# Selective-scan layer followed by spatial attention layer over batched images

A Trainium2 kernel in raw Bass, and a series of changes to it. Each change is traced through the code, then its result is given.

The kernel runs each image through a selective-scan layer and then an attention layer, as phases that keep intermediates in `dram` scratch tensors and a few weights in `keep`. Inside a phase every engine has its own instruction stream in a block, and only explicit semaphores, raised by `then_inc` and awaited by `wait_ge`, order one stream against another. In `layer0_project` the tensor engine writes projection tiles into PSUM banks 0 to 3 and the x_proj and dt products into banks 4 to 7. The scalar engine unloads tiles and evaluates Silu and the pieces of softplus, the vector engine does the four-tap convolution and the softplus arithmetic, and four sets of `views` over `u_raw` and `u_c` rotate as softplus buffers. `layer0_finish` gates the scan output, convolves it in 3 by 3 windows by quarters of the image into `acc`, multiplies by `w_out` through a three-slot `ps` ring and adds the residual.

## The inputs

The reference program's inputs, by name, type and shape:

~~~text
x: float32 [4, 192, 64, 64]
L0_conv_gn_gamma: float32 [192]
L0_conv_gn_beta: float32 [192]
L0_conv_in_proj_w: float32 [768, 192]
L0_conv_conv1d_w: float32 [384, 4]
L0_conv_conv1d_b: float32 [384]
L0_conv_x_proj_w: float32 [44, 384]
L0_conv_dt_proj_w: float32 [384, 12]
L0_conv_dt_proj_b: float32 [384]
L0_conv_A_log: float32 [384, 16]
L0_conv_Dskip: float32 [384]
L0_conv_le_w: float32 [384, 1, 3, 3]
L0_conv_out_proj_w: float32 [192, 384]
L0_conv_proj_out_w: float32 [192, 192]
L1_conv_w_qkv: float32 [576, 192]
L1_conv_b_qkv: float32 [576]
L1_conv_w_dw: float32 [576, 1, 3, 3]
L1_conv_b_dw: float32 [576]
L1_conv_w_proj: float32 [192, 192]
L1_conv_b_proj: float32 [192]
L1_conv_temperature: float32 [4, 1, 1]
~~~

## The kernel

This version passes the check below. Parts that the changes do not touch are left out, as marked.

~~~python
from contextlib import ExitStack
import concourse.bass as bass
import numpy as np
from concourse import mybir
F32 = mybir.dt.float32
F16 = mybir.dt.float16
ALU = mybir.AluOpType
ACT = mybir.ActivationFunctionType
ds = bass.ds
C = 192
H = W = 64
L = H * W
CB = 96
NCB = C // CB
DIN = 2 * C
DB = DIN // 128
NST = 16
DTR = 12
GROUP = C // 32
HEADS = 4
HD = C // HEADS
BANK = 512
NCH = L // BANK
ROWS = BANK // W
TC = 1024
NTC = L // TC
KT = L // 128
PADW = W + 2
QSCALE = 64.0
VROW = 64
SHIFT_FREE = 60.0
class Count:
    def __init__(self, sem):
        self.sem, self.n = sem, 0
    def on(self, ins, by=1):
        ins.then_inc(self.sem, by)
        self.n += by
        return self.n
# ... lines 39 to 42 left out
class Phase:
    def __init__(self, nc, name):
        self.nc, self.name, self.ctx, self.sems = nc, f"{name}{nc.next_id()}", ExitStack(), []
# ... lines 46 to 52 left out
    def sb(self, name, shape, dt=F32):
        return self.ctx.enter_context(self.nc.sbuf_tensor(f"{self.name}_{name}", shape, dt))
    def ps(self, name, shape):
        return self.ctx.enter_context(self.nc.psum_tensor(f"{self.name}_ps_{name}", shape, F32))
    def sem(self, name):
        s = self.ctx.enter_context(self.nc.semaphore(f"{self.name}_{name}"))
        self.sems.append(s)
        return s
def setup(nc, io, keep):
    with Phase(nc, "setup") as ph:
# ... lines 63 to 85 left out
        with nc.Block() as block:
            @block.sync
            def _(sp):
                for dst, src in loads:
                    sp.dma_start(dst, src).then_inc(loaded, 16)
            @block.tensor
            def _(pe):
                pe.wait_ge(loaded, 16 * len(loads))
                for m in range(DB):
                    for k in range(NCB):
                        mm = pe.matmul(comb_ps[:, m, 0:C], op_w[:, k, m * 128:(m + 1) * 128], po_w[:, k, :],
                                       start=(k == 0), stop=(k == NCB - 1))
                mm.then_inc(combined, 1)
            @block.scalar
            def _(act):
                act.wait_ge(loaded, 16 * len(loads))
                act.activation(keep["a"][:, :, :], keep["a"][:, :, :], ACT.Exp).then_inc(a_exp, 1)
            @block.vector
            def _(dve):
                dve.wait_ge(loaded, 16 * len(loads))
                dve.tensor_scalar(keep["le"][:, :, 4:5], keep["le"][:, :, 4:5], 1.0, None, ALU.add)
                dve.tensor_scalar(keep["temp"][:, 0, :], temp[:, :], 1.0 / QSCALE ** 2, None, ALU.mult)
                dve.tensor_scalar(tabs[:, :], temp[:, :], -1.0, None, ALU.mult).then_inc(tmp, 1)
                dve.wait_ge(tmp, 1)
                dve.tensor_tensor(tabs[:, :], tabs[:, :], temp[:, :], ALU.max).then_inc(tmp, 1)
                dve.wait_ge(tmp, 2)
                dve.tensor_scalar(tabs[:, :], tabs[:, :], -1.0, SHIFT_FREE, ALU.mult, ALU.add).then_inc(tmp, 1)
                dve.wait_ge(tmp, 3)
                dve.tensor_scalar(keep["temp"][:, 1, :], tabs[:, :], 0.0, None, ALU.min)
                dve.wait_ge(a_exp, 1)
                dve.tensor_scalar(keep["a"][:, :, :], keep["a"][:, :, :], -1.0, None, ALU.mult)
                dve.wait_ge(combined, 1)
                dve.tensor_copy(keep["w_out"][:, :, :], comb_ps[:, :, 0:C])
def share(i, n, total):
    return range(total * i // n, total * (i + 1) // n)
def load_image(q, dst, src, sem):
    for k in range(NCB):
        for half in range(2):
            cols = slice(half * L // 2, (half + 1) * L // 2)
            q.dma_start(dst[:, k, cols], src[:, k, cols]).then_inc(sem[2 * k + half], 16)
class GroupNorm:
    EPS = 1e-5
# ... lines 128 to 160 left out
    def vector(self, dve):
        step = Count(self.step)
        def then(ins):
            dve.wait_ge(self.step, step.on(ins))
        for k in range(NCB):
            for c in range(NCH):
                if self.x_in and c % (NCH // 2) == 0:
                    dve.wait_ge(self.x_in[2 * k + c // (NCH // 2)], 16)
                ins = dve.bn_stats(self.chunk_stats[:, k, c, :], self.x[:, k, c * BANK:(c + 1) * BANK])
        then(ins)
# ... lines 171 to 175 left out
        then(dve.tensor_tensor(self.tmp[:, :], mean, mean, ALU.mult))
        dve.tensor_tensor(self.chan[:, 1, :], self.tmp[:, :], var, ALU.add).then_inc(self.rows, 1)
        dve.wait_ge(self.rows, 1)
        dve.wait_ge(self.means, 1)
        then(dve.tensor_copy(self.grp[:, :, :], self.ps[0:CB, 0:2 * NCB].rearrange("p (a b) -> p a b", a=2)))
        gm, gsq = self.grp[:, 0, :], self.grp[:, 1, :]
        then(dve.tensor_tensor(self.std[:, :], gm, gm, ALU.mult))
        dve.scalar_tensor_tensor(self.tmp[:, :], gsq, self.EPS, self.std[:, :], ALU.add, ALU.subtract).then_inc(self.var, 1)
        dve.wait_ge(self.var, 1)
        dve.wait_ge(self.root, 1)
# ... lines 186 to 193 left out
        then(dve.tensor_tensor(self.chan[:, 1, :], self.chan[:, 1, :], var, ALU.mult))
        dve.tensor_tensor(self.chan[:, 1, :], self.chan[:, 1, :], self.tmp[:, :], ALU.add).then_inc(self.rows, 1)
        dve.wait_ge(self.rows, 2)
        dve.wait_ge(self.means, 2)
        then(dve.tensor_copy(self.tot[:, :], self.ps[0:CB, 0:2]))
        then(dve.tensor_tensor(self.std[:, 0:1], self.tot[:, 0:1], self.tot[:, 0:1], ALU.mult))
        dve.scalar_tensor_tensor(self.tmp[:, 0:1], self.tot[:, 1:2], self.EPS, self.std[:, 0:1],
                                 ALU.add, ALU.subtract).then_inc(self.var, 1)
        dve.wait_ge(self.var, 2)
        dve.wait_ge(self.root, 2)
# ... lines 204 to 210 left out
def layer0_project(nc, io, keep, dram, b):
    with Phase(nc, "l0pre") as ph:
# ... lines 213 to 226 left out
        e_ready, w_ready, ln_ready = ph.sem("e_ready"), ph.sem("w_ready"), ph.sem("ln_ready")
        tap_done, half_ready, rest_ready = ph.sem("tap_done"), ph.sem("half_ready"), ph.sem("rest_ready")
        delta_ready = ph.sem("delta_ready")
        delta_stored = [ph.sem(f"delta_stored{i}") for i in range(4)]
        u_stored, bc_stored = ph.sem("u_stored"), ph.sem("bc_stored")
        NT = 2 * DB * NCH
        NEARLY = (DB + 1) * NCH
        NQ = DB * NTC
        NSETS = 4
        views = [[t[:, r, i * TC:(i + 1) * TC] for i in range(4)] for t in (u_raw, u_c) for r in range(2)]
        conv_b, dt_b = keep["inner"][:, 0, :], keep["inner"][:, 1, :]
        conv_w = keep["inner"][:, 3:7, :]
        with nc.Block() as block:
            @block.sync
            def _(sp):
                load_image(sp, x, io["x"][ds(b, 1)].rearrange("a (k p) l -> p (a k) l", p=CB), gn.x_in)
                sp.dma_start(w_in[:, :, :], io["in_proj_t"]).then_inc(w_in_in, 16)
                for m in range(DB):
                    sp.wait_ge(u_ready, m + 1)
                    sp.dma_start(dram["u"][m], u_c[:, m, :]).then_inc(u_stored, 16)
                sp.wait_ge(dbl_ready, NCH)
                sp.dma_start(dram["bc"], dbl[DTR:, :]).then_inc(bc_stored, 16)
                for q in range(NQ):
                    m, c = divmod(q, NTC)
                    sp.wait_ge(delta_ready, q + 1)
                    sp.dma_start(dram["delta"][m][:, c * TC:(c + 1) * TC], views[q % NSETS][2]
                                 ).then_inc(delta_stored[q % NSETS], 16)
                sp.wait_ge(u_stored, 16 * DB)
                sp.wait_ge(bc_stored, 16)
                sp.wait_ge(z_stored[0], 32)
                sp.wait_ge(z_stored[1], 16)
                for s in delta_stored:
                    sp.wait_ge(s, 16 * NQ // NSETS)
            @block.tensor
            def _(pe):
                gn.tensor(pe)
                pe.wait_ge(w_in_in, 16)
                pe.wait_ge(x_norm, NCB)
                def project(t):
                    m, c = divmod(t, NCH)
                    if t >= 4:
                        pe.wait_ge(tile_read, t - 3)
                    if t == NEARLY:
                        pe.wait_ge(dbl_ready, NCH)
                    for k in range(NCB):
                        mm = pe.matmul(ps[:, t % 4, :], w_in[:, k, m * 128:(m + 1) * 128],
                                       x[:, k, c * BANK:(c + 1) * BANK], start=(k == 0), stop=(k == NCB - 1))
                    mm.then_inc(tile_done, 1)
                for t in range(NEARLY):
                    project(t)
                pe.wait_ge(u_ready, DB)
                for c in range(NCH):
                    if c >= 4:
                        pe.wait_ge(dbl_ready, c - 3)
                    for k in range(DB):
                        mm = pe.matmul(ps[0:DTR + 2 * NST, 4 + c % 4, :], keep["x_proj"][:, k, :],
                                       u_c[:, k, c * BANK:(c + 1) * BANK], start=(k == 0), stop=(k == DB - 1))
                    mm.then_inc(xp_done, 1)
                pe.wait_ge(dbl_ready, NCH)
                for q in range(NQ):
                    m, chunk = divmod(q, NTC)
                    if q >= 2:
                        pe.wait_ge(dt_read, q - 1)
                    for c in range(2):
                        col = chunk * TC + c * BANK
                        mm = pe.matmul(ps[:, 4 + 2 * (q % 2) + c, :], keep["dt_proj"][:, m, :],
                                       dbl[0:DTR, col:col + BANK], start=True, stop=True)
                    mm.then_inc(dt_done, 1)
                    for t in share(q, NQ, NT - NEARLY):
                        project(NEARLY + t)
            @block.scalar
            def _(act):
                gn.scalar(act)
                def unload_u(m):
                    if m == 0:
                        act.wait_ge(pads, 1)
                    if m >= 2:
                        act.wait_ge(conv, 2 * (m - 1))
                    for c in range(NCH):
                        t = m * NCH + c
                        act.wait_ge(tile_done, t + 1)
                        src = ps[:, t % 4, :].rearrange("p (r two w) -> p r two w", two=2, w=W)
                        dst = u_raw[:, m % 2, 3 + c * BANK:3 + (c + 1) * BANK].rearrange(
                            "p (r two w) -> p r two w", two=2, w=W)
                        act.activation(dst[:, :, 0, :], src[:, :, 0, :], ACT.Copy)
                        act.activation(dst[:, :, 1, :], src[:, :, 1, ::-1], ACT.Copy).then_inc(tile_read, 1)
                def silu_u(m):
                    act.wait_ge(conv, 2 * (m + 1))
                    act.activation(u_c[:, m, :], u_c[:, m, :], ACT.Silu, bias=conv_b[:, m:m + 1]).then_inc(u_ready, 1)
                def silu_z(t):
                    m, c = t // NCH - DB, t % NCH
                    if m >= 2 and c == 0:
                        act.wait_ge(z_stored[m % 2], 16)
                    act.wait_ge(tile_done, t + 1)
                    act.activation(z_s[:, m % 2, c * BANK:(c + 1) * BANK], ps[:, t % 4, :], ACT.Silu).then_inc(tile_read, 1)
                    if c == NCH - 1:
                        act.wait_ge(tile_read, t + 1)
                        act.dma_start(dram["z"][m], z_s[:, m % 2, :]).then_inc(z_stored[m % 2], 16)
                unload_u(0)
                unload_u(1)
                silu_u(0)
                unload_u(2)
                silu_u(1)
                for t in range(DB * NCH, NEARLY):
                    silu_z(t)
                silu_u(2)
                def softplus_front(q):
                    m, buf = q // NTC, views[q % NSETS]
                    v = ps[:, 4 + 2 * (q % 2):6 + 2 * (q % 2), :].rearrange("p a b -> p (a b)")
                    act.wait_ge(dt_done, q + 1)
                    if q >= NSETS:
                        act.wait_ge(delta_ready, q - NSETS + 1)
                        act.wait_ge(delta_stored[q % NSETS], 16 * (q // NSETS))
                    elif q == 2:
                        act.wait_ge(u_stored, 16 * DB)
                    act.activation(buf[0], v, ACT.Abs, bias=dt_b[:, m:m + 1]).then_inc(dt_abs, 1)
                    act.activation(buf[3], v, ACT.Relu, bias=dt_b[:, m:m + 1]).then_inc(dt_read, 1)
                    act.wait_ge(dt_abs, q + 1)
                    act.activation(buf[0], buf[0], ACT.Exp, scale=-1.0).then_inc(e_ready, 1)
                def softplus_ln(q):
                    buf = views[q % NSETS]
                    act.wait_ge(w_ready, q + 1)
                    act.activation(buf[2], buf[1], ACT.Ln).then_inc(ln_ready, 1)
                for q in range(NQ + 1):
                    if q < NQ:
                        softplus_front(q)
                    if q >= 1:
                        softplus_ln(q - 1)
                    if q < NQ:
                        for t in share(q, NQ, NT - NEARLY):
                            silu_z(NEARLY + t)
            @block.vector
            def _(dve):
                dve.memset(u_raw[:, :, 0:3], 0.0).then_inc(pads, 1)
                gn.vector(dve)
                for k in range(NCB):
                    dve.tensor_scalar(x[:, k, :], x[:, k, :], gn.scale[:, k:k + 1], gn.shift[:, k:k + 1],
                                      ALU.mult, ALU.add).then_inc(x_norm, 1)
                tap = Count(tap_done)
                for m in range(DB):
                    order = [(k, half) for half in range(2) for k in range(4)]
                    last = {}
                    for k, half in order if m == 0 else sorted(order):
                        lo = half * L // 2
                        dst = u_c[:, m, lo:lo + L // 2]
                        src = u_raw[:, m % 2, lo + k:lo + k + L // 2]
                        w = conv_w[:, k, m:m + 1]
                        if k == 0:
                            dve.wait_ge(tile_read, NCH * m + NCH // 2 * (half + 1))
                            ins = dve.tensor_scalar(dst, src, w, None, ALU.mult)
                        else:
                            dve.wait_ge(tap_done, last[half])
                            ins = dve.scalar_tensor_tensor(dst, src, w, dst, ALU.mult, ALU.add)
                        if k < 3:
                            last[half] = tap.on(ins)
                        else:
                            ins.then_inc(conv, 1)
                for c in range(NCH):
                    dve.wait_ge(xp_done, c + 1)
                    dve.tensor_copy(dbl[:, c * BANK:(c + 1) * BANK], ps[0:DTR + 2 * NST, 4 + c % 4, :]).then_inc(dbl_ready, 1)
                def add_one(q):
                    buf = views[q % NSETS]
                    dve.wait_ge(e_ready, q + 1)
                    dve.tensor_scalar(buf[1], buf[0], 1.0, None, ALU.add).then_inc(w_ready, 1)
                def correct(q):
                    buf = views[q % NSETS]
                    dve.wait_ge(w_ready, q + 1)
                    dve.scalar_tensor_tensor(buf[0], buf[1], -1.0, buf[0], ALU.add, ALU.subtract).then_inc(half_ready, 1)
                    dve.wait_ge(half_ready, q + 1)
                    dve.wait_ge(dt_read, q + 1)
                    dve.tensor_tensor(buf[3], buf[3], buf[0], ALU.subtract).then_inc(rest_ready, 1)
                def finish(q):
                    buf = views[q % NSETS]
                    dve.wait_ge(rest_ready, q + 1)
                    dve.wait_ge(ln_ready, q + 1)
                    dve.tensor_tensor(buf[2], buf[2], buf[3], ALU.add).then_inc(delta_ready, 1)
                for q in range(NQ + 1):
                    if q < NQ:
                        add_one(q)
                    if q >= 1:
                        finish(q - 1)
                    if q < NQ:
                        correct(q)
class Attention:
    def __init__(self, ph, keep, dram, b, units, s_bufs, o_bufs):
        self.keep, self.units, self.steps = keep, units, len(units) * KT
        self.s_bufs, self.o_bufs = s_bufs, o_bufs
        self.order = list(dict.fromkeys(h for h, _ in units))
        self.kv_bufs, self.q_bufs = min(2, len(self.order)), min(2, len(units))
        if not units:
            return
        pick = lambda name: dram[name][ds(b, 1)]
        self.dq = pick("q").rearrange("a s c l -> (a s) c l")
        self.dk = pick("k").rearrange("a s c l -> (a s) c l")
        self.dv = pick("v").rearrange("a h p t c -> (a h) p t c")
# ... lines 422 to 455 left out
    def store(self, sp, i):
# ... lines 457 to 459 left out
        for half in range(2):
            sp.dma_start(self.do[rows, ds(col + half * BANK, BANK)],
                         self.o[half * VROW:half * VROW + HD, buf, :]).then_inc(self.stored[buf], 16)
            sp.dma_start(self.dden[h:h + 1, ds(col + half * BANK, BANK)],
                         self.o[half * VROW + HD:half * VROW + HD + 1, buf, :]).then_inc(self.stored[buf], 16)
    def end(self, sp):
        for buf in range(self.o_bufs if self.units else 0):
            sp.wait_ge(self.stored[buf], 64 * len(range(buf, len(self.units), self.o_bufs)))
    def ones_beside_v(self, pool):
        if self.units:
# ... lines 470 to 527 left out
def scan_alone(nc, keep, dram):
    with Phase(nc, "scan") as ph:
        NS = NST * DB
        ALL = NS * NTC
        R = 3
# ... lines 533 to 543 left out
        YS = 4
# ... lines 545 to 573 left out
            def _(sp):
                load_chunk(sp, 0, 0)
                load_bc(sp, 0)
                for m in range(1, DB):
                    load_chunk(sp, 0, m)
                for a in range(1, NST * NTC):
                    load_bc(sp, a)
                    j, n = divmod(a, NST)
                    if n == R + 1 and j >= 1:
                        for m in range(DB):
                            store_y(sp, (j - 1) * DB + m)
                    if n == R + 2 and j + 1 < NTC:
                        for m in range(DB):
                            load_chunk(sp, j + 1, m)
                for m in range(DB):
                    store_y(sp, (NTC - 1) * DB + m)
                for m in range(DB):
                    sp.wait_ge(y_stored[m], 16 * NTC)
            @block.tensor
            def _(pe):
                pe.wait_ge(prepared, 1)
                for s in range(ALL):
                    j, n, m, _ = split(s)
                    i = j * DB + m
                    if n == 0:
                        pe.wait_ge(chunk_in[j % 2][m], 32 * (j // 2 + 1))
                        if i >= YS:
                            pe.wait_ge(y_ready, i - YS + 1)
                        for c in range(0, TC, BANK):
                            pe.matmul(sums[:, i % YS, c:c + BANK], skip[:, m, :], u[:, j % 2, m, c:c + BANK],
                                      start=True, stop=False)
                    pe.wait_ge(hc_ready, s + 1)
                    for c in range(0, TC, BANK):
                        mm = pe.matmul(sums[:, i % YS, c:c + BANK], keep["ident"][:, :], hc[:, s % R, c:c + BANK],
                                       start=False, stop=(n == NST - 1))
                    mm.then_inc(summed, 1)
            @block.scalar
            def _(act):
                def decay(s):
                    j, n, m, _ = split(s)
                    if n == 0:
                        act.wait_ge(chunk_in[j % 2][m], 32 * (j // 2 + 1))
                    act.activation(da[:, s % R, :], delta[:, j % 2, m, :], ACT.Exp,
                                   scale=keep["a"][:, m, n:n + 1]).then_inc(da_ready, 1)
                for s in range(R):
                    decay(s)
                act.wait_ge(prepared, 1)
                for s in range(ALL):
                    j, n, m, _ = split(s)
                    col, i = s % NS, j * DB + m
                    act.wait_ge(h_ready, s + 1)
                    act.activation(carry[:, col:col + 1], h[:, s % R, TC - 1:TC], ACT.Copy).then_inc(carried, 1)
                    if s + R < ALL:
                        decay(s + R)
                    if n == NST - 1:
                        act.wait_ge(summed, s + 1)
                        if j >= 1:
                            act.wait_ge(y_stored[m], 16 * j)
                        act.activation(y[:, m, :], sums[:, i % YS, :], ACT.Copy).then_inc(y_ready, 1)
# ... lines 633 to 675 left out
def scan_and_attend(nc, keep, dram, b, scan, units):
    with Phase(nc, "mix") as ph:
        att = Attention(ph, keep, dram, b, units, *((2, 1) if scan else (3, 2)))
        NS = NST * DB
        ALL = NS * NTC
        PIECES = TC // BANK
        NG, NU = att.steps, len(units)
        chunk_in = [[ph.sem(f"chunk_in{i}_{m}") for m in range(DB)] for i in range(2)]
        y_stored = [ph.sem(f"y_stored{i}") for i in range(2)]
        BCS = 3
# ... lines 686 to 702 left out
        def place(q):
            s, i = divmod(q, PIECES)
            return s, slice(i * BANK, (i + 1) * BANK)
# ... lines 706 to 724 left out
        with nc.Block(no_gpsimd_drain=True) as block:
            @block.sync
            def _(sp):
# ... lines 728 to 752 left out
                if scan:
                    for i in range(2):
                        sp.wait_ge(y_stored[i], 16 * DB * len(range(i, NTC, 2)))
                att.end(sp)
            @block.tensor
            def _(pe):
                for g in range(NG):
                    att.tensor(pe, g)
            @block.scalar
            def _(act):
                def decay(s):
                    j, n, m, _ = split(s)
                    if n == 0:
                        act.wait_ge(chunk_in[j % 2][m], 32 * (j // 2 + 1))
                    if s >= 3:
                        act.wait_ge(h_ready, (s - 2) * PIECES)
                    act.activation(da[:, s % 3, :], delta[:, j % 2, m, :], ACT.Exp,
                                   scale=keep["a"][:, m, n:n + 1]).then_inc(da_ready, 1)
# ... lines 771 to 784 left out
            def _(pool):
                att.ones_beside_v(pool)
                if not scan:
                    return
                for q in range(ALL * PIECES):
                    s, cols = place(q)
                    j, n, m, _ = split(s)
                    pool.wait_ge(hc_ready, q + 1)
                    if n == 0:
                        pool.wait_ge(y_init, DB * j + m + 1)
                    else:
                        pool.wait_ge(y_done, q + 1 - DB * PIECES)
                    pool.tensor_tensor(y[:, j % 2, m, cols], y[:, j % 2, m, cols], hc[:, s % 3, cols],
                                       ALU.add).then_inc(y_done, 1)
            @block.vector
            def _(dve):
# ... lines 801 to 827 left out
                def recur(q):
# ... lines 829 to 836 left out
                    dve.tensor_tensor_scan(h[:, q % 3, :], da[:, s % 3, cols], h[:, q % 3, :], carry[:, col:col + 1],
                                           ALU.mult, ALU.add).then_inc(h_ready, 1)
                def keep_last(q):
                    col = place(q)[0] % NS
# ... lines 841 to 861 left out
def layer0_finish(nc, io, keep, dram, x, b, units):
    with Phase(nc, "l0post") as ph:
# ... lines 864 to 873 left out
        QROWS = TC // W
        PER = TC // BANK
        NT = NTC * NCB * PER
# ... lines 877 to 881 left out
        with nc.Block(no_gpsimd_drain=True) as block:
            @block.sync
            def _(sp):
                for m in range(DB):
                    for half in range(2):
                        cols = slice(half * L // 2, (half + 1) * L // 2)
                        if m >= 1:
                            sp.wait_ge(gated, 2 * (2 * (m - 1) + half + 1))
                        sp.dma_start(y_in[:, cols], dram["y"][m][:, cols]).then_inc(yz_in[half], 16)
                        sp.dma_start(z_in[:, cols], dram["z"][m][:, cols]).then_inc(yz_in[half], 16)
                    if m == 0:
                        for i in range(min(2, len(units))):
                            att.load(sp, i)
                sp.dma_start(x[:, :, :], io["x"][ds(b, 1)].rearrange("a (k p) l -> p (a k) l", p=CB)).then_inc(x_in, 16)
                for i in range(len(units)):
                    att.store(sp, i)
                dst = dram["x1"][ds(b, 1)].rearrange("a k p l -> p (a k) l")
                for quarter in range(NTC):
                    sp.wait_ge(x1_ready, NCB * PER * (quarter + 1))
                    cols = slice(quarter * TC, (quarter + 1) * TC)
                    sp.dma_start(dst[:, :, cols], x[:, :, cols]).then_inc(stored, 16)
                sp.wait_ge(stored, 16 * NTC)
                att.end(sp)
            @block.gpsimd
            def _(pool):
                for m in range(DB):
                    pool.memset(pad[:, m, 0::PADW - 1, :], 0.0)
                    pool.memset(pad[:, m, 1:H + 1, 0::PADW - 1], 0.0).then_inc(border, 1)
                att.ones_beside_v(pool)
            @block.tensor
            def _(pe):
                for g in range(att.steps):
                    att.tensor(pe, g)
                for t in range(NT):
                    quarter, mo, _, cols = place(t)
                    pe.wait_ge(conv, max(DB * (quarter + 1), 2 * DB - 1))
                    if t >= 3:
                        pe.wait_ge(x1_ready, t - 2)
                    for k in range(DB):
                        mm = pe.matmul(ps[0:CB, t % 3, :], keep["w_out"][:, k, mo * CB:(mo + 1) * CB],
                                       acc[:, quarter % 2, k, cols], start=(k == 0), stop=(k == DB - 1))
                    mm.then_inc(tile_done, 1)
            @block.scalar
            def _(act):
                for g in range(att.steps):
                    att.scalar(act, g)
                    if (i := att.finished(g)) is not None:
                        att.read_by_scalar(act, i)
            @block.vector
            def _(dve):
                taps = Count(tap)
                def gate(m, half):
                    rows = slice(half * H // 4, (half + 1) * H // 4)
                    inner = pad[:, m, 1:H + 1, 1:W + 1].rearrange("p (r two) w -> p r two w", two=2)[:, rows]
                    yv = y_in[:, :].rearrange("p (r two w) -> p r two w", two=2, w=W)[:, rows]
                    zv = z_in[:, :].rearrange("p (r two w) -> p r two w", two=2, w=W)[:, rows]
                    dve.wait_ge(yz_in[half], 32 * (m + 1))
                    dve.tensor_tensor(inner[:, :, 0, :], yv[:, :, 0, :], zv[:, :, 0, :], ALU.mult).then_inc(gated, 1)
                    dve.tensor_tensor(inner[:, :, 1, :], yv[:, :, 1, ::-1], zv[:, :, 1, :], ALU.mult).then_inc(gated, 1)
                def convolve(places, between={}):
                    for quarter, m in places:
                        dve.wait_ge(gated, 4 * m + (2 if quarter == 0 else 4))
                        dve.wait_ge(border, m + 1)
                        if quarter >= 2:
                            dve.wait_ge(tile_done, NCB * PER * (quarter - 1))
                    last = {}
                    for k in range(9):
                        for quarter, m in places:
                            dst = acc[:, quarter % 2, m, :].rearrange("p (r w) -> p r w", w=W)
                            r = quarter * QROWS + k // 3
                            src = pad[:, m, r:r + QROWS, k % 3:k % 3 + W]
                            w = keep["le"][:, m, k:k + 1]
                            if k == 0:
                                ins = dve.tensor_scalar(dst, src, w, None, ALU.mult)
                            else:
                                dve.wait_ge(tap, last[quarter, m])
                                ins = dve.scalar_tensor_tensor(dst, src, w, dst, ALU.mult, ALU.add)
                            if k < 8:
                                last[quarter, m] = taps.on(ins)
                            else:
                                ins.then_inc(conv, 1)
                        for t in between.get(k, ()):
                            residual(t)
                def residual(t):
                    _, mo, cols, _ = place(t)
                    dve.wait_ge(tile_done, t + 1)
                    dve.tensor_tensor(x[:, mo, cols], ps[0:CB, t % 3, :], x[:, mo, cols], ALU.add).then_inc(x1_ready, 1)
                gate(0, 0)
                convolve([(0, 0)])
                gate(0, 1)
                convolve([(1, 0)])
                for m in range(1, DB):
                    gate(m, 0)
                    gate(m, 1)
                    convolve([(0, m), (1, m)])
                dve.wait_ge(x_in, 16)
                rest = [(quarter, m) for quarter in range(2, NTC) for m in range(DB)]
                QT = NCB * PER
                read = 0
                for i in range(0, len(rest), 2):
                    pair = rest[i:i + 2]
                    ahead = QT * (pair[-1][0] - 2) + 1
                    for t in range(read, ahead):
                        residual(t)
                    read = max(read, ahead)
                    done = QT * (pair[0][0] if i else 2)
                    extra = list(range(read, min(done, read + 4)))
                    convolve(pair, {4: extra[:2], 7: extra[2:]})
                    read += len(extra)
                for t in range(read, NT):
                    residual(t)
def layer1_project(nc, io, keep, dram, x, b, units):
    with Phase(nc, "l1pre") as ph:
        NB = 3 * NCB
        NQK = 2 * NCB
        NQKV = NB * NCH
        w_qkv = ph.sb("w_qkv", [CB, NCB, 3 * C])
        pad = ph.sb("pad", [CB, 2, PADW, PADW])
        qkv = ph.sb("qkv", [CB, 2, L])
        sq = ph.sb("sq", [CB, 2, TC])
        vt = ph.sb("vt", [128, 2, KT, HD])
        hi = ph.sb("hi", [CB, L], F16)
        lo = ph.sb("lo", [CB, L], F16)
# ... lines 1005 to 1021 left out
        HALF = L // 2
        PIECES = NCH if units else 0
# ... lines 1024 to 1038 left out
        AHEAD = att.steps // 8
        BESIDE = att.steps // 12
        BEHIND = (att.steps - AHEAD - (NB - 2) * BESIDE) // (NB - 2)
# ... lines 1042 to 1058 left out
        def load_piece(sp, i):
# ... lines 1060 to 1064 left out
            for h in range(HEADS):
                k, half = divmod(h, 2)
                src = dram["rden"][h:h + 1, cols].partition_broadcast(HD).rearrange("p a l -> p (a l)")
                sp.dma_start(fin_r[i % 2][half * HD:(half + 1) * HD, k, :], src).then_inc(sem, 16)
        with nc.Block(no_gpsimd_drain=True) as block:
            @block.sync
            def _(sp):
# ... lines 1072 to 1074 left out
                for j in range(NQK):
# ... lines 1076 to 1086 left out
                    for part, (src, ready) in enumerate(((hi, hi_ready), (lo, lo_ready))):
                        sp.wait_ge(ready, 2 * (j + 1))
                        sp.dma_start(dst[part, (j % NCB) * CB:(j % NCB + 1) * CB, :], src[:, :]).then_inc(parts_stored, 16)
                    if j == NQK - 2 and units:
                        att.end(sp)
# ... lines 1092 to 1098 left out
                for i in range(PIECES):
                    sp.wait_ge(tile_read, tail_tile["finish", i, NCB - 1] + 1)
                    dst = io["out"][ds(b - 1, 1)].rearrange("a (k p) l -> p (a k) l", p=CB)
                    sp.dma_start(dst[:, :, i * BANK:(i + 1) * BANK], fin_out[:, i % 2, :, :]).then_inc(out_stored[i % 2], 16)
# ... lines 1103 to 1108 left out
            def _(pool):
                for i in range(2):
                    pool.memset(pad[:, i, 0::PADW - 1, :], 0.0)
                    pool.memset(pad[:, i, 1:H + 1, 0::PADW - 1], 0.0).then_inc(border, 1)
                att.ones_beside_v(pool)
            @block.tensor
            def _(pe):
                def project(j, steps):
                    if j == 0:
                        pe.wait_ge(w_loaded, 16)
                        pe.wait_ge(x_norm, NCB)
                    for c in range(NCH):
                        t = j * NCH + c
                        if t >= 2:
                            pe.wait_ge(tile_read, t - 1)
                        for k in range(NCB):
                            mm = pe.matmul(ps[0:CB, t % 2, :], w_qkv[:, k, j * CB:(j + 1) * CB],
                                           x[:, k, c * BANK:(c + 1) * BANK], start=(k == 0), stop=(k == NCB - 1))
                        mm.then_inc(tile_done, 1)
                        for s in share(c, NCH, len(steps)):
                            att.tensor(pe, steps[s])
# ... lines 1130 to 1144 left out
                def turn_v(j, g):
                    if j == 1 and g < KT // 8:
                        pe.wait_ge(conv_half, NB)
                    else:
                        pe.wait_ge(conv, NQK + 1 + j)
                    t = tail_tile["turn", j, g]
                    pe.wait_ge(tile_read, t - 1)
                    for i in range(4):
                        col = (4 * g + i) * 128
                        mm = pe.transpose(ps[:, t % 2, i * CB:(i + 1) * CB], qkv[:, j % 2, col:col + 128],
                                          keep["ident"][0:CB, 0:CB])
                    mm.then_inc(tile_done, 1)
                def finish(i, mo):
                    t = tail_tile["finish", i, mo]
                    pe.wait_ge(scaled, i + 1)
                    pe.wait_ge(tile_read, t - 1)
                    for k in range(NCB):
                        pe.matmul(ps[0:CB, t % 2, :], keep["w_proj"][:, k, mo * CB:(mo + 1) * CB], fin_o[i % 2][:, k, :],
                                  start=(k == 0), stop=False)
                    pe.matmul(ps[0:CB, t % 2, :], keep["ident"][0:CB, 0:CB], fin_x1[i % 2][:, mo, :],
                              start=False, stop=True).then_inc(tile_done, 1)
                for what, arg in plan():
                    if what == "attend":
# ... lines 1168 to 1180 left out
            def _(act):
                def unload(j, steps):
                    if j == 0:
                        act.wait_ge(border, 2)
                    if j >= 2:
                        act.wait_ge(conv, j - 1)
                    for c in range(NCH):
                        t = j * NCH + c
                        act.wait_ge(tile_done, t + 1)
                        act.activation(pad[:, j % 2, 1 + c * ROWS:1 + (c + 1) * ROWS, 1:W + 1],
                                       ps[0:CB, t % 2, :].rearrange("p (r w) -> p r w", w=W), ACT.Identity,
# ... lines 1192 to 1318 left out
def layer1_finish(nc, io, keep, dram, b):
    with Phase(nc, "l1post") as ph:
# ... lines 1321 to 1330 left out
        PER = TC // BANK
        NT = NTC * NCB * PER
# ... lines 1333 to 1338 left out
            def _(sp):
                d = dram["den"][ds(b, 1)].rearrange("a h (t l) -> (a h t) l", l=128)
                sp.dma_start(den[:, :], d).then_inc(den_in, 16)
                for i in range(NTC):
                    cols = slice(i * TC, (i + 1) * TC)
                    sp.dma_start(o[:, :, cols], dram["o"][ds(b, 1)].rearrange("a (k p) l -> p (a k) l", p=CB)[:, :, cols]
                                 ).then_inc(o_in[i], 16)
                    sp.dma_start(x[:, :, cols], dram["x1"][ds(b, 1)].rearrange("a k p l -> p (a k) l")[:, :, cols]
                                 ).then_inc(o_in[i], 16)
                dst = io["out"][ds(b, 1)].rearrange("a (k p) l -> p (a k) l", p=CB)
                for i in range(NTC):
                    cols = slice(i * TC, (i + 1) * TC)
                    sp.wait_ge(ready, NCB * PER * (i + 1))
                    sp.dma_start(dst[:, :, cols], x[:, :, cols]).then_inc(stored, 16)
                sp.wait_ge(stored, 16 * NTC)
            @block.scalar
            def _(act):
                act.wait_ge(den_inv, 1)
                act.dma_start(dram["rden"].rearrange("h (t l) -> (h t) l", l=128), den[:, :]).then_inc(inv_stored, 16)
                act.wait_ge(inv_stored, 16)
                for i in range(NTC):
                    cols = slice(i * TC, (i + 1) * TC)
                    for h in range(HEADS):
                        k, half = divmod(h, 2)
                        src = dram["rden"][h:h + 1, cols].partition_broadcast(HD).rearrange("p a l -> p (a l)")
                        act.dma_start(r[half * HD:(half + 1) * HD, k, cols], src).then_inc(r_in[i], 16)
            @block.tensor
            def _(pe):
                for t in range(NT):
                    mo, cols = place(t)
                    pe.wait_ge(scaled, t // (NCB * PER) + 1)
                    if t >= 8:
                        pe.wait_ge(ready, t - 7)
                    for k in range(NCB):
                        mm = pe.matmul(ps[0:CB, t % 8, :], keep["w_proj"][:, k, mo * CB:(mo + 1) * CB],
                                       o[:, k, cols], start=(k == 0), stop=(k == NCB - 1))
                    mm.then_inc(tile_done, 1)
            @block.vector
            def _(dve):
                dve.wait_ge(den_in, 16)
                dve.reciprocal(den[:, :], den[:, :]).then_inc(den_inv, 1)
                def scale(i):
                    cols = slice(i * TC, (i + 1) * TC)
                    dve.wait_ge(o_in[i], 32)
                    dve.wait_ge(r_in[i], 16 * HEADS)
                    dve.tensor_tensor(o[:, :, cols], o[:, :, cols], r[:, :, cols], ALU.mult).then_inc(scaled, 1)
                scale(0)
                for i in range(NTC):
                    if i + 1 < NTC:
                        scale(i + 1)
                    for t in range(NCB * PER * i, NCB * PER * (i + 1)):
                        mo, cols = place(t)
                        dve.wait_ge(tile_done, t + 1)
                        dve.scalar_tensor_tensor(x[:, mo, cols], ps[0:CB, t % 8, :], b_proj[:, mo:mo + 1], x[:, mo, cols],
                                                 ALU.add, ALU.add).then_inc(ready, 1)
def build(nc, io):
# ... lines 1395 to 1401 left out
    dram = {k: nc.dram_tensor(f"scratch_{k}", shape, dt, kind="Internal").ap() for k, (shape, dt) in scratch.items()}
# ... lines 1403 to 1408 left out
    with ExitStack() as ctx:
        keep = {k: ctx.enter_context(nc.sbuf_tensor(f"keep_{k}", shape, F32)) for k, shape in kept.items()}
        setup(nc, io, keep)
        everything = [(h, chunk) for h in range(HEADS) for chunk in range(NTC)]
        def between(b, units0, units1):
            with nc.sbuf_tensor(f"x_between{nc.next_id()}", [CB, NCB, L], F32) as x:
# ... lines 1415 to 1457 left out
def kernel(**inputs):
# ... lines 1459 to 1462 left out
    for name, a in lay_out(inputs).items():
        a = np.ascontiguousarray(a)
        arrays[f"in_{name}"] = a
        io[name] = nc.dram_tensor(f"in_{name}", a.shape, mybir.dt.from_np(a.dtype), kind="ExternalInput").ap()
    batches = io["x"].shape[0]
    io["out"] = nc.dram_tensor("out", (batches, C, L), F32, kind="ExternalOutput").ap()
# ... lines 1469 to 1472 left out
~~~

## The check

Each version is built for the chip and then run in the instruction-level simulator with its race detector on. The run must end, and the outputs must be finite and agree with the reference within bounds. A version can fail by a data race (a PSUM bank conflict among them), a semaphore race, a deadlock, NaN or inf, wrong values, a read of memory that it has not written, or a refusal by the build. The simulator fills memory that was never written with NaN and refuses most reads of bytes that still belong to an earlier tile.

## Change 1, to the kernel above

~~~diff
--- before.py
+++ after.py
@@ -364,23 +364,20 @@
                                       ALU.mult, ALU.add).then_inc(x_norm, 1)
                 tap = Count(tap_done)
                 for m in range(DB):
-                    order = [(k, half) for half in range(2) for k in range(4)]
-                    last = {}
-                    for k, half in order if m == 0 else sorted(order):
+                    for half in range(2):
                         lo = half * L // 2
                         dst = u_c[:, m, lo:lo + L // 2]
-                        src = u_raw[:, m % 2, lo + k:lo + k + L // 2]
-                        w = conv_w[:, k, m:m + 1]
-                        if k == 0:
-                            dve.wait_ge(tile_read, NCH * m + NCH // 2 * (half + 1))
-                            ins = dve.tensor_scalar(dst, src, w, None, ALU.mult)
-                        else:
-                            dve.wait_ge(tap_done, last[half])
-                            ins = dve.scalar_tensor_tensor(dst, src, w, dst, ALU.mult, ALU.add)
-                        if k < 3:
-                            last[half] = tap.on(ins)
-                        else:
-                            ins.then_inc(conv, 1)
+                        dve.wait_ge(tile_read, NCH * m + NCH // 2 * (half + 1))
+                        for k in range(4):
+                            src = u_raw[:, m % 2, lo + k:lo + k + L // 2]
+                            w = conv_w[:, k, m:m + 1]
+                            if k == 0:
+                                ins = dve.tensor_scalar(dst, src, w, None, ALU.mult)
+                            else:
+                                ins = dve.scalar_tensor_tensor(dst, src, w, dst, ALU.mult, ALU.add)
+                            if k < 3:
+                                dve.wait_ge(tap_done, tap.on(ins))
+                        ins.then_inc(conv, 1)
                 for c in range(NCH):
                     dve.wait_ge(xp_done, c + 1)
                     dve.tensor_copy(dbl[:, c * BANK:(c + 1) * BANK], ps[0:DTR + 2 * NST, 4 + c % 4, :]).then_inc(dbl_ready, 1)
~~~

The change makes the depthwise convolution finish all four taps of one half before starting the other, waiting on `tap_done` after each of the first three taps. Two things are to be checked: whether every tap that reads `dst` waits until the tap before it has landed, and whether `conv` still reaches the counts that `silu_u` and `unload_u` await only once the halves they rely on are done.

Tap 0 writes `dst` by `dve.tensor_scalar`; taps 1 to 3 read and rewrite it by `scalar_tensor_tensor`. After taps 0, 1 and 2 stands `dve.wait_ge(tap_done, tap.on(ins))`. `Count.on` attaches the increment and returns the new total, so tap k + 1 is held until tap k has raised it. This is the semaphore that the Trainium skill (VectorE: DVE Perf Modes) asks for in a same-engine read-after-write. Only these taps raise `tap_done`, 18 times in all, and the next half writes other columns, so tap 3 needs no wait behind it.

`ins.then_inc(conv, 1)` stands after the tap loop, where `ins` is tap 3, so each `m` adds two. `silu_u(m)` awaits 2 * (m + 1), both halves of its block. `unload_u(2)` awaits 2, the two halves of block 0 that read the same `u_raw` slot. The convolution's own `tile_read` counts, 8 * m + 4 and 8 * m + 8, need the unloads up to `unload_u(m)`: blocks 0 and 1 await no `conv`, and block 2, behind `silu_u(0)`, awaits the 2 that block 0 gives. Every wait is met by earlier work.

Verdict: it passes the check.

Result: the version passed the check.

## Change 2, on top of change 1

~~~diff
--- before.py
+++ after.py
@@ -292,8 +292,9 @@
                         mm = pe.matmul(ps[:, 4 + 2 * (q % 2) + c, :], keep["dt_proj"][:, m, :],
                                        dbl[0:DTR, col:col + BANK], start=True, stop=True)
                     mm.then_inc(dt_done, 1)
-                    for t in share(q, NQ, NT - NEARLY):
-                        project(NEARLY + t)
+                    if q % 4 == 3:
+                        for t in share(q // 4, NQ // 4, NT - NEARLY):
+                            project(NEARLY + t)
             @block.scalar
             def _(act):
                 gn.scalar(act)
@@ -347,13 +348,15 @@
                     buf = views[q % NSETS]
                     act.wait_ge(w_ready, q + 1)
                     act.activation(buf[2], buf[1], ACT.Ln).then_inc(ln_ready, 1)
-                for q in range(NQ + 1):
+                for q in range(0, NQ + 2, 2):
                     if q < NQ:
                         softplus_front(q)
-                    if q >= 1:
+                        softplus_front(q + 1)
+                    if q >= 2:
+                        softplus_ln(q - 2)
                         softplus_ln(q - 1)
-                    if q < NQ:
-                        for t in share(q, NQ, NT - NEARLY):
+                    if q % 4 == 2 and q < NQ:
+                        for t in share(q // 4, NQ // 4, NT - NEARLY):
                             silu_z(NEARLY + t)
             @block.vector
             def _(dve):
@@ -397,13 +400,13 @@
                     dve.wait_ge(rest_ready, q + 1)
                     dve.wait_ge(ln_ready, q + 1)
                     dve.tensor_tensor(buf[2], buf[2], buf[3], ALU.add).then_inc(delta_ready, 1)
-                for q in range(NQ + 1):
-                    if q < NQ:
-                        add_one(q)
-                    if q >= 1:
-                        finish(q - 1)
-                    if q < NQ:
-                        correct(q)
+                for q in range(0, NQ + 2, 2):
+                    for i in (q, q + 1) if q < NQ else ():
+                        add_one(i)
+                    for i in (q - 2, q - 1) if q >= 2 else ():
+                        finish(i)
+                    for i in (q, q + 1) if q < NQ else ():
+                        correct(i)
 class Attention:
     def __init__(self, ph, keep, dram, b, units, s_bufs, o_bufs):
         self.keep, self.units, self.steps = keep, units, len(units) * KT
~~~

The change handles softplus steps in pairs on the scalar and vector engines, and issues the late `project` tiles and their `silu_z` once per four steps. Two things are to be checked: whether each `softplus_front` wait on `delta_ready` is met by a `finish` that can already run, and whether the `project` and `silu_z` batches proceed without each waiting on the other through `dt_read`, `tile_done` and `tile_read`.

`softplus_front(q)` for `q` >= 4 awaits `delta_ready` q - 3, raised by `finish(q - 4)`. In scalar turn q the two fronts therefore need `finish(q - 4)` and `finish(q - 3)`, both in vector turn q - 2. That turn starts with two `add_one` calls, fed by the fronts of scalar turn q - 2. Its `finish` calls need the logarithms issued behind the fronts of that same scalar turn, and those need `w_ready` from vector turn q - 4. All of these precede front q, so the wait is met.

`share` deals tiles 32–36, 37–41 and 42–47. They are projected after softplus steps 3, 7 and 11 and read by `silu_z` after fronts 3, 7 and 11. Step 3 awaits `dt_read` 2 from front 1, ahead of any late `silu_z`. Tiles 32 to 35 await `tile_read` 29 to 32, reached before the loop; tile 36 awaits 33, given by `silu_z(32)`. Step 6 awaits `dt_read` 5 from front 4, which follows `silu_z(36)`, whose tile was issued before step 4. Steps 7 and 11 likewise need only fronts 5 and 9, so neither engine waits on later work of the other.

Verdict: it passes the check.

Result: the version passed the check.

## Change 3, to the kernel above

~~~diff
--- before.py
+++ after.py
@@ -292,8 +292,9 @@
                         mm = pe.matmul(ps[:, 4 + 2 * (q % 2) + c, :], keep["dt_proj"][:, m, :],
                                        dbl[0:DTR, col:col + BANK], start=True, stop=True)
                     mm.then_inc(dt_done, 1)
-                    for t in share(q, NQ, NT - NEARLY):
-                        project(NEARLY + t)
+                    if q % 4 == 3:
+                        for t in share(q // 4, NQ // 4, NT - NEARLY):
+                            project(NEARLY + t)
             @block.scalar
             def _(act):
                 gn.scalar(act)
@@ -400,13 +401,13 @@
                     dve.wait_ge(rest_ready, q + 1)
                     dve.wait_ge(ln_ready, q + 1)
                     dve.tensor_tensor(buf[2], buf[2], buf[3], ALU.add).then_inc(delta_ready, 1)
-                for q in range(NQ + 1):
-                    if q < NQ:
-                        add_one(q)
-                    if q >= 1:
-                        finish(q - 1)
-                    if q < NQ:
-                        correct(q)
+                for q in range(0, NQ + 2, 2):
+                    for i in (q, q + 1) if q < NQ else ():
+                        add_one(i)
+                    for i in (q - 2, q - 1) if q >= 2 else ():
+                        finish(i)
+                    for i in (q, q + 1) if q < NQ else ():
+                        correct(i)
 class Attention:
     def __init__(self, ph, keep, dram, b, units, s_bufs, o_bufs):
         self.keep, self.units, self.steps = keep, units, len(units) * KT
~~~

The change issues the late `project` tiles once per four steps and pairs the vector engine's softplus steps, keeping the scalar engine's loop single-stepped. Two things are to be checked: whether each `tile_done` count that `silu_z` awaits is reachable without a `dt_read` from a later `softplus_front`, and whether the paired `add_one` and `finish` calls wait only on `e_ready` and `ln_ready` counts the scalar order can supply.

The scalar engine's turn 0 is `softplus_front(0)` and then `silu_z` for `share(0, NQ, NT - NEARLY)`, which is range(0, 1): `silu_z(32)`. It awaits `tile_done` 33, the increment of `project(32)`. The tensor engine now issues `project(32)` only under `if q % 4 == 3`, after the dt matmuls of step 3. Steps 0 and 1 have no `dt_read` wait, and step 2 awaits `dt_read` 1, which front 0 gives. Step 3 awaits `dt_read` 2, raised by `softplus_front(1)` in scalar turn 1, behind `silu_z(32)` on the same queue. So `silu_z(32)` needs `project(32)`, that needs step 3, that needs front 1, and front 1 needs `silu_z(32)` to leave the queue: a closed circle.

On the vector engine `add_one(0)` gets `e_ready` 1 and `add_one(1)` awaits 2, again from front 1. The paired order asks only for fronts and logarithms that single steps issue in sequence, so it forms no circle of its own. It is stopped here, however, and `finish(0)` is never reached, so the sync engine's first `delta_ready` wait stands too. The phase cannot end.

Verdict: it deadlocks.

Result: the version deadlocked.

~~~text
DeadlockException: Deadlock detected!
simulate(): machine quiescent with 24 timeline(s) still parked — deadlock:
  core 0 I-145: parked on SemWait { wait: SyncWait { sync_type: semaphore, id: 133, ant_name: Some("l0pre127_delta_ready"), wait_mode: sem_ge_imm, wait_value: Some(1), wait_reg: None }, receive_overhead_ns: 0 }
  core 0 I-28053: parked on DeviceAcquire { device: Engine { engine: Activation, component: WAIT_STAGE }, role: OTHER, parts: DeviceParts { mask: 65535, mode: 0 } }
  core 0 I-28054: parked on DeviceAcquire { device: Engine { engine: Activation, component: WAIT_STAGE }, role: OTHER, parts: DeviceParts { mask: 65535, mode: 0 } }
  core 0 I-28055: parked on DeviceAcquire { device: Engine { engine: Activation, component: WAIT_STAGE }, role: OTHER, parts: DeviceParts { mask: 65535, mode: 0 } }
[cut]
~~~

## Change 4, on top of change 2

~~~diff
--- before.py
+++ after.py
@@ -236,6 +236,8 @@
         views = [[t[:, r, i * TC:(i + 1) * TC] for i in range(4)] for t in (u_raw, u_c) for r in range(2)]
         conv_b, dt_b = keep["inner"][:, 0, :], keep["inner"][:, 1, :]
         conv_w = keep["inner"][:, 3:7, :]
+        def dt_result(q):
+            return ps[:, 4 + 2 * (q % 2):6 + 2 * (q % 2), :].rearrange("p a b -> p (a b)")
         with nc.Block() as block:
             @block.sync
             def _(sp):
@@ -287,6 +289,7 @@
                     m, chunk = divmod(q, NTC)
                     if q >= 2:
                         pe.wait_ge(dt_read, q - 1)
+                        pe.wait_ge(dt_abs, q - 1)
                     for c in range(2):
                         col = chunk * TC + c * BANK
                         mm = pe.matmul(ps[:, 4 + 2 * (q % 2) + c, :], keep["dt_proj"][:, m, :],
@@ -333,7 +336,7 @@
                 silu_u(2)
                 def softplus_front(q):
                     m, buf = q // NTC, views[q % NSETS]
-                    v = ps[:, 4 + 2 * (q % 2):6 + 2 * (q % 2), :].rearrange("p a b -> p (a b)")
+                    v = dt_result(q)
                     act.wait_ge(dt_done, q + 1)
                     if q >= NSETS:
                         act.wait_ge(delta_ready, q - NSETS + 1)
@@ -341,7 +344,6 @@
                     elif q == 2:
                         act.wait_ge(u_stored, 16 * DB)
                     act.activation(buf[0], v, ACT.Abs, bias=dt_b[:, m:m + 1]).then_inc(dt_abs, 1)
-                    act.activation(buf[3], v, ACT.Relu, bias=dt_b[:, m:m + 1]).then_inc(dt_read, 1)
                     act.wait_ge(dt_abs, q + 1)
                     act.activation(buf[0], buf[0], ACT.Exp, scale=-1.0).then_inc(e_ready, 1)
                 def softplus_ln(q):
@@ -367,23 +369,35 @@
                                       ALU.mult, ALU.add).then_inc(x_norm, 1)
                 tap = Count(tap_done)
                 for m in range(DB):
-                    for half in range(2):
+                    order = [(k, half) for half in range(2) for k in range(4)]
+                    last = {}
+                    for k, half in order if m == 0 else sorted(order):
                         lo = half * L // 2
                         dst = u_c[:, m, lo:lo + L // 2]
-                        dve.wait_ge(tile_read, NCH * m + NCH // 2 * (half + 1))
-                        for k in range(4):
-                            src = u_raw[:, m % 2, lo + k:lo + k + L // 2]
-                            w = conv_w[:, k, m:m + 1]
-                            if k == 0:
-                                ins = dve.tensor_scalar(dst, src, w, None, ALU.mult)
-                            else:
-                                ins = dve.scalar_tensor_tensor(dst, src, w, dst, ALU.mult, ALU.add)
-                            if k < 3:
-                                dve.wait_ge(tap_done, tap.on(ins))
-                        ins.then_inc(conv, 1)
+                        src = u_raw[:, m % 2, lo + k:lo + k + L // 2]
+                        w = conv_w[:, k, m:m + 1]
+                        if k == 0:
+                            dve.wait_ge(tile_read, NCH * m + NCH // 2 * (half + 1))
+                            ins = dve.tensor_scalar(dst, src, w, None, ALU.mult)
+                        else:
+                            dve.wait_ge(tap_done, last[half])
+                            ins = dve.scalar_tensor_tensor(dst, src, w, dst, ALU.mult, ALU.add)
+                        if k < 3:
+                            last[half] = tap.on(ins)
+                        else:
+                            ins.then_inc(conv, 1)
                 for c in range(NCH):
                     dve.wait_ge(xp_done, c + 1)
                     dve.tensor_copy(dbl[:, c * BANK:(c + 1) * BANK], ps[0:DTR + 2 * NST, 4 + c % 4, :]).then_inc(dbl_ready, 1)
+                def positive(q):
+                    m = q // NTC
+                    dve.wait_ge(dt_done, q + 1)
+                    if q >= NSETS:
+                        dve.wait_ge(delta_ready, q - NSETS + 1)
+                    elif q == 2:
+                        dve.wait_ge(u_stored, 16 * DB)
+                    dve.tensor_scalar(views[q % NSETS][3], dt_result(q), dt_b[:, m:m + 1], 0.0, ALU.add, ALU.max
+                                      ).then_inc(dt_read, 1)
                 def add_one(q):
                     buf = views[q % NSETS]
                     dve.wait_ge(e_ready, q + 1)
@@ -401,6 +415,8 @@
                     dve.wait_ge(ln_ready, q + 1)
                     dve.tensor_tensor(buf[2], buf[2], buf[3], ALU.add).then_inc(delta_ready, 1)
                 for q in range(0, NQ + 2, 2):
+                    for i in (q, q + 1) if q < NQ else ():
+                        positive(i)
                     for i in (q, q + 1) if q < NQ else ():
                         add_one(i)
                     for i in (q - 2, q - 1) if q >= 2 else ():
~~~

The change moves softplus's Relu to a vector-engine `positive`, adds a `dt_abs` wait before `ps` reuse, and restores the interleaved convolution taps. Two things are to be checked: whether the `ACT.Abs` read and the `positive` read of one `dt_result(q)` are kept from the same `ps` banks at once, and whether `views[q % NSETS][3]` is free of earlier readers when `positive` writes it.

`dt_result(0)` is `ps[:, 4:6, :]`, PSUM banks 4 and 5 on all partitions. The scalar engine reads it by `ACT.Abs` after `act.wait_ge(dt_done, q + 1)`. The vector engine reads it in `positive` after `dve.wait_ge(dt_done, q + 1)`. For `q` = 0 no further wait applies on either side, so one increment of `dt_done` releases both readers of the same banks. The new `pe.wait_ge(dt_abs, q - 1)` holds only the tensor engine's rewrite two steps later, and `add_one`'s wait on `e_ready` stands behind `positive`. No line orders the two reads. The Trainium skill (PSUM — Partial Sum Buffer) states that two engines on one bank and quadrant collide, reads included, and that colliding readers mostly get wrong data.

`views[q % NSETS][3]` is read last by `finish(q - 4)`, and `positive` awaits `delta_ready` q - 3 for it, raised one vector turn earlier. For the first use of the `u_c` sets it awaits `u_stored` 48. That buffer is free; the unordered pair of reads at step 0 already breaks the version.

Verdict: it fails with a data race.

Result: the version failed with a data race.

~~~text
PsumBankConflict: PSUM bank conflict (core 0): Activation READ(l0pre127_ps_ps) and the earlier DVE READ(l0pre127_ps_ps) both use PSUM bank 4, partitions 0-31, and nothing orders them: the earlier instruction is DVE instruction #84 and engine Activation is only synchronized with DVE instructions through #83. Two engines may not access one 2048-byte PSUM bank within the same 32-partition quadrant at the same time, reads included and whether or not their bytes overlap (here partitions 0-127 on DVE and 0-127 on Activation): the bank is one single-ported RAM per partition and the hardware does not arbitrate. On trn2 the NEFF runs to completion and NRT reports TRAINIUM_NC_ERROR_TYPE_PSUM_COLLISION (NRT_EXEC_COMPLETED_WITH_ERR, code 1004), a colliding read can return corrupted data and a colliding Activation or DVE write is mostly dropped; measured for every pairing of a PE write, an Activation read or write and a DVE read or write in one block, clean across quadrants and across banks. Order the two with a semaphore wait, or put them on different banks. (neuron-cc's scheduler fences such pairs, in a pass concourse does not run; Tile serializes the accesses to each PSUM bank.)
[cut]
~~~

## Change 5, on top of change 2

~~~diff
--- before.py
+++ after.py
@@ -367,20 +367,23 @@
                                       ALU.mult, ALU.add).then_inc(x_norm, 1)
                 tap = Count(tap_done)
                 for m in range(DB):
-                    for half in range(2):
+                    order = [(k, half) for half in range(2) for k in range(4)]
+                    last = {}
+                    for k, half in order if m == 0 else sorted(order):
                         lo = half * L // 2
                         dst = u_c[:, m, lo:lo + L // 2]
-                        dve.wait_ge(tile_read, NCH * m + NCH // 2 * (half + 1))
-                        for k in range(4):
-                            src = u_raw[:, m % 2, lo + k:lo + k + L // 2]
-                            w = conv_w[:, k, m:m + 1]
-                            if k == 0:
-                                ins = dve.tensor_scalar(dst, src, w, None, ALU.mult)
-                            else:
-                                ins = dve.scalar_tensor_tensor(dst, src, w, dst, ALU.mult, ALU.add)
-                            if k < 3:
-                                dve.wait_ge(tap_done, tap.on(ins))
-                        ins.then_inc(conv, 1)
+                        src = u_raw[:, m % 2, lo + k:lo + k + L // 2]
+                        w = conv_w[:, k, m:m + 1]
+                        if k == 0:
+                            dve.wait_ge(tile_read, NCH * m + NCH // 2 * (half + 1))
+                            ins = dve.tensor_scalar(dst, src, w, None, ALU.mult)
+                        else:
+                            dve.wait_ge(tap_done, last[half])
+                            ins = dve.scalar_tensor_tensor(dst, src, w, dst, ALU.mult, ALU.add)
+                        if k < 3:
+                            last[half] = tap.on(ins)
+                        else:
+                            ins.then_inc(conv, 1)
                 for c in range(NCH):
                     dve.wait_ge(xp_done, c + 1)
                     dve.tensor_copy(dbl[:, c * BANK:(c + 1) * BANK], ps[0:DTR + 2 * NST, 4 + c % 4, :]).then_inc(dbl_ready, 1)
~~~

The change interleaves the convolution's two halves tap by tap for every `m` after the first, waiting on `tap_done` just before each dependent tap. Two things are to be checked: whether `last[half]` always names the `tap_done` count of the preceding tap on the same `dst`, and whether `tile_read` and `conv` waits let `unload_u`, `silu_u` and the convolution advance in the new order.

`last` is emptied for every `m`, and `last[half] = tap.on(ins)` stores the total after each of taps 0 to 2 under that tap's own half. For `m` = 0 the list runs half 0 and then half 1, with totals 1 to 3 and 4 to 6. For `m` = 1 `sorted(order)` alternates the halves: tap 0 gives 7 and 8; tap 1 awaits 7 and 8 and gives 9 and 10; tap 2 awaits 9 and 10 and gives 11 and 12; tap 3 awaits 11 and 12. Block 2 adds six to each. Every awaited total is the previous tap on the same half of `dst`, so each read finds landed data.

In blocks 1 and 2 tap 0 of half 1 awaits `tile_read` 8 * m + 8, now ahead of tap 1 of half 0. `unload_u(1)` awaits no `conv`, so 16 is reached. `unload_u(2)` awaits `conv` 2, which block 0 alone gives, so 24 is reached. Tap 3 of each half raises `conv`, two per block; `silu_u(m)` still awaits 2 * (m + 1). `silu_u(1)` stands behind `unload_u(2)`, so the wait for `conv` 4 holds back no unload that block 1 or block 2 needs.

Verdict: it passes the check.

Result: the version passed the check.

## Change 6, on top of change 2

~~~diff
--- before.py
+++ after.py
@@ -236,6 +236,8 @@
         views = [[t[:, r, i * TC:(i + 1) * TC] for i in range(4)] for t in (u_raw, u_c) for r in range(2)]
         conv_b, dt_b = keep["inner"][:, 0, :], keep["inner"][:, 1, :]
         conv_w = keep["inner"][:, 3:7, :]
+        def dt_result(q):
+            return ps[:, 4 + 2 * (q % 2):6 + 2 * (q % 2), :].rearrange("p a b -> p (a b)")
         with nc.Block() as block:
             @block.sync
             def _(sp):
@@ -331,9 +333,9 @@
                 for t in range(DB * NCH, NEARLY):
                     silu_z(t)
                 silu_u(2)
-                def softplus_front(q):
+                def magnitude(q):
                     m, buf = q // NTC, views[q % NSETS]
-                    v = ps[:, 4 + 2 * (q % 2):6 + 2 * (q % 2), :].rearrange("p a b -> p (a b)")
+                    v = dt_result(q)
                     act.wait_ge(dt_done, q + 1)
                     if q >= NSETS:
                         act.wait_ge(delta_ready, q - NSETS + 1)
@@ -341,7 +343,8 @@
                     elif q == 2:
                         act.wait_ge(u_stored, 16 * DB)
                     act.activation(buf[0], v, ACT.Abs, bias=dt_b[:, m:m + 1]).then_inc(dt_abs, 1)
-                    act.activation(buf[3], v, ACT.Relu, bias=dt_b[:, m:m + 1]).then_inc(dt_read, 1)
+                def decay(q):
+                    buf = views[q % NSETS]
                     act.wait_ge(dt_abs, q + 1)
                     act.activation(buf[0], buf[0], ACT.Exp, scale=-1.0).then_inc(e_ready, 1)
                 def softplus_ln(q):
@@ -350,8 +353,10 @@
                     act.activation(buf[2], buf[1], ACT.Ln).then_inc(ln_ready, 1)
                 for q in range(0, NQ + 2, 2):
                     if q < NQ:
-                        softplus_front(q)
-                        softplus_front(q + 1)
+                        magnitude(q)
+                        magnitude(q + 1)
+                        decay(q)
+                        decay(q + 1)
                     if q >= 2:
                         softplus_ln(q - 2)
                         softplus_ln(q - 1)
@@ -384,6 +389,15 @@
                 for c in range(NCH):
                     dve.wait_ge(xp_done, c + 1)
                     dve.tensor_copy(dbl[:, c * BANK:(c + 1) * BANK], ps[0:DTR + 2 * NST, 4 + c % 4, :]).then_inc(dbl_ready, 1)
+                def positive(q):
+                    m = q // NTC
+                    dve.wait_ge(dt_abs, q + 1)
+                    if q >= NSETS:
+                        dve.wait_ge(delta_ready, q - NSETS + 1)
+                    elif q == 2:
+                        dve.wait_ge(u_stored, 16 * DB)
+                    dve.tensor_scalar(views[q % NSETS][3], dt_result(q), dt_b[:, m:m + 1], 0.0, ALU.add, ALU.max
+                                      ).then_inc(dt_read, 1)
                 def add_one(q):
                     buf = views[q % NSETS]
                     dve.wait_ge(e_ready, q + 1)
@@ -401,6 +415,8 @@
                     dve.wait_ge(ln_ready, q + 1)
                     dve.tensor_tensor(buf[2], buf[2], buf[3], ALU.add).then_inc(delta_ready, 1)
                 for q in range(0, NQ + 2, 2):
+                    for i in (q, q + 1) if q < NQ else ():
+                        positive(i)
                     for i in (q, q + 1) if q < NQ else ():
                         add_one(i)
                     for i in (q - 2, q - 1) if q >= 2 else ():
~~~

The change moves softplus's Relu to a vector-engine `positive` that waits on `dt_abs`, and splits `softplus_front` into paired `magnitude` and `decay` calls. Two things are to be checked: whether `dt_read`, now raised by `positive`, guarantees that both reads of `dt_result(q)` are over before `ps` is rewritten, and whether `positive`, placed ahead of `finish`, waits only on `delta_ready` counts from earlier iterations.

Step q, from 2 on, writes banks 4 + 2 * (q % 2) and the next one, after `pe.wait_ge(dt_read, q - 1)`. That count is raised by `positive(q - 2)`, which itself starts behind `dve.wait_ge(dt_abs, q + 1)` with its own index, so the `ACT.Abs` of step q - 2 is complete before `positive` reads. One `dt_read` therefore stands for both reads, and the two never share a bank unordered. `magnitude(q)` returns to those banks only after `dt_done` q + 1, which lies behind that rewrite. The other pair of banks serves the neighbouring step.

In vector turn q, from 4 on, `positive(q)` and `positive(q + 1)` await `delta_ready` q - 3 and q - 2, from `finish(q - 4)` and `finish(q - 3)`. Both stand in vector turn q - 2, already issued by the same engine. They need the logarithms that scalar turn q - 2 issues behind its `magnitude` and `decay` pairs, and those pairs need `dt_read` up to q - 2, from vector turn q - 4. In turn 2 `positive` awaits `u_stored` 48, which depends on no softplus step. The new calls hold no `finish` that they themselves need.

Verdict: it passes the check.

Result: the version passed the check.

## Change 7, on top of change 1

~~~diff
--- before.py
+++ after.py
@@ -935,58 +935,39 @@
                     dve.wait_ge(yz_in[half], 32 * (m + 1))
                     dve.tensor_tensor(inner[:, :, 0, :], yv[:, :, 0, :], zv[:, :, 0, :], ALU.mult).then_inc(gated, 1)
                     dve.tensor_tensor(inner[:, :, 1, :], yv[:, :, 1, ::-1], zv[:, :, 1, :], ALU.mult).then_inc(gated, 1)
-                def convolve(places, between={}):
-                    for quarter, m in places:
-                        dve.wait_ge(gated, 4 * m + (2 if quarter == 0 else 4))
-                        dve.wait_ge(border, m + 1)
-                        if quarter >= 2:
-                            dve.wait_ge(tile_done, NCB * PER * (quarter - 1))
-                    last = {}
+                def convolve(quarter, m):
+                    dve.wait_ge(gated, 4 * m + (2 if quarter == 0 else 4))
+                    dve.wait_ge(border, m + 1)
+                    if quarter >= 2:
+                        dve.wait_ge(tile_done, NCB * PER * (quarter - 1))
+                    dst = acc[:, quarter % 2, m, :].rearrange("p (r w) -> p r w", w=W)
                     for k in range(9):
-                        for quarter, m in places:
-                            dst = acc[:, quarter % 2, m, :].rearrange("p (r w) -> p r w", w=W)
-                            r = quarter * QROWS + k // 3
-                            src = pad[:, m, r:r + QROWS, k % 3:k % 3 + W]
-                            w = keep["le"][:, m, k:k + 1]
-                            if k == 0:
-                                ins = dve.tensor_scalar(dst, src, w, None, ALU.mult)
-                            else:
-                                dve.wait_ge(tap, last[quarter, m])
-                                ins = dve.scalar_tensor_tensor(dst, src, w, dst, ALU.mult, ALU.add)
-                            if k < 8:
-                                last[quarter, m] = taps.on(ins)
-                            else:
-                                ins.then_inc(conv, 1)
-                        for t in between.get(k, ()):
-                            residual(t)
+                        r = quarter * QROWS + k // 3
+                        src = pad[:, m, r:r + QROWS, k % 3:k % 3 + W]
+                        w = keep["le"][:, m, k:k + 1]
+                        if k == 0:
+                            ins = dve.tensor_scalar(dst, src, w, None, ALU.mult)
+                        else:
+                            ins = dve.scalar_tensor_tensor(dst, src, w, dst, ALU.mult, ALU.add)
+                        if k < 8:
+                            dve.wait_ge(tap, taps.on(ins))
+                    ins.then_inc(conv, 1)
                 def residual(t):
                     _, mo, cols, _ = place(t)
                     dve.wait_ge(tile_done, t + 1)
                     dve.tensor_tensor(x[:, mo, cols], ps[0:CB, t % 3, :], x[:, mo, cols], ALU.add).then_inc(x1_ready, 1)
-                gate(0, 0)
-                convolve([(0, 0)])
-                gate(0, 1)
-                convolve([(1, 0)])
-                for m in range(1, DB):
+                for m in range(DB):
                     gate(m, 0)
+                    convolve(0, m)
                     gate(m, 1)
-                    convolve([(0, m), (1, m)])
+                    convolve(1, m)
                 dve.wait_ge(x_in, 16)
-                rest = [(quarter, m) for quarter in range(2, NTC) for m in range(DB)]
-                QT = NCB * PER
-                read = 0
-                for i in range(0, len(rest), 2):
-                    pair = rest[i:i + 2]
-                    ahead = QT * (pair[-1][0] - 2) + 1
-                    for t in range(read, ahead):
-                        residual(t)
-                    read = max(read, ahead)
-                    done = QT * (pair[0][0] if i else 2)
-                    extra = list(range(read, min(done, read + 4)))
-                    convolve(pair, {4: extra[:2], 7: extra[2:]})
-                    read += len(extra)
-                for t in range(read, NT):
-                    residual(t)
+                for quarter in range(2, NTC + 2):
+                    for m in range(DB):
+                        for t in share(m, DB, NCB * PER):
+                            residual((quarter - 2) * NCB * PER + t)
+                        if quarter < NTC:
+                            convolve(quarter, m)
 def layer1_project(nc, io, keep, dram, x, b, units):
     with Phase(nc, "l1pre") as ph:
         NB = 3 * NCB
~~~

The change makes `layer0_finish` convolve one quarter and channel block at a time, waiting after each of the first eight taps, and spreads the first eight `residual` calls between the later convolutions. Two things are to be checked: whether enough `residual` calls precede each `convolve` for its `tile_done` wait to be met through the three-slot `ps` ring, and whether the `conv` counts awaited by the matmuls cover the `acc` blocks they read.

A quarter has NCB * PER = 4 output tiles, and from tile 3 on the tensor engine awaits `x1_ready` t - 2, since `ps` has three slots. `share(m, DB, NCB * PER)` gives one, one and two residuals for `m` = 0, 1, 2. At quarter 2 `residual(0)` comes first; tiles 1 and 2 need no residual and tile 3 needs `x1_ready` 1, so `tile_done` 4 is reached for `convolve(2, 0)`. At quarter 3 `residual(4)` has brought `x1_ready` to 5, which is what tile 7 awaits, so `tile_done` 8 is reached too. Those counts are also what frees the reused half of `acc`. Residuals 8 to 15 follow without convolutions.

The matmuls await `conv` max(DB * (quarter + 1), 2 * DB - 1): 5, 6, 9 and 12. The first loop convolves (0, 0), (1, 0), (0, 1), (1, 1), (0, 2), (1, 2), so quarter 0 is whole at 5 and quarter 1 at 6. Quarters 2 and 3 add three each, whole at 9 and 12. Inside a block `dve.wait_ge(tap, taps.on(ins))` follows each of the first eight taps, so the ninth, which raises `conv`, builds on landed sums.

Verdict: it passes the check.

Result: the version passed the check.
